# A change to a kernel

A Trainium2 kernel in Tile. Each change is traced through the code before it is run; then its result is given, and at the end why.

## The inputs

From the reference program:

~~~python
kernel_name = 'mk_cond_resid_d4_seqx_r4_c012d0'
~~~

The reference program's inputs, by name, type and shape:

~~~text
x: float32 [64, 64, 512]
itok_B_0_15: int32 [64]
itok_B_0_6: int32 [64]
itok_Bx257_0_4111: int32 [64, 257]
itok_B_37_3939: int32 [64]
itok_B_0_7: int32 [64]
fside_8xS_0: float32 [8, 64]
L0_cond_W: float32 [16, 512, 512]
L0_cond_b: float32 [16, 512]
L1_cond_W: float32 [512, 512]
L1_cond_A: float32 [8, 16, 512]
L1_cond_Bm: float32 [8, 512, 16]
L1_cond_scalings: float32 [8]
L2_cond_Wq: float32 [512, 512]
L2_cond_Wk: float32 [256, 512]
L2_cond_Wv: float32 [256, 512]
L2_cond_Wo: float32 [512, 512]
L2_cond_q_norm_scale: float32 [64]
L2_cond_k_norm_scale: float32 [64]
L2_cond_k_blocks: float32 [4112, 4, 16, 64]
L2_cond_v_blocks: float32 [4112, 4, 16, 64]
L3_cond_weights: float32 [8, 64, 64]
~~~

## The kernel

This version passes the check below. Parts that the changes do not touch are left out, as marked.

~~~python
from contextlib import ExitStack
import numpy as np
import concourse.bacc as bacc
import concourse.bass as bass
import concourse.tile as tile
from concourse import mybir
from concourse._compat import with_exitstack
from concourse.bass_utils import run_bass_kernel_spmd
from concourse.masks import make_identity
F32 = mybir.dt.float32
I32 = mybir.dt.int32
AF = mybir.ActivationFunctionType
ALU = mybir.AluOpType
AX = mybir.AxisListType
PSUM = bass.MemoryType.PSUM
DRAM = bass.MemoryType.DRAM
B, T, D = 64, 64, 512
NTOK = B * T
KC = D // 128
E = 16
NA, RANK = 8, 16
H, G, HD = 8, 4, 64
BLOCK, NBLK, WINDOW = 16, 257, 256
HALF = HD // 2
EPS = 1e-6
THETA = 10000.0
SCALE = 256.0 ** -0.5
NSUB = 8
NR = (WINDOW - 1 + T + BLOCK - 1 + BLOCK - 1) // BLOCK
NW = (T + BLOCK - 1 + BLOCK - 1) // BLOCK
NPOS = WINDOW + T
NM = 2 * WINDOW + T
NEG = -1.0e30
JOLD = (WINDOW - 1 + BLOCK - 1) // BLOCK + 1
OLD = B * JOLD * BLOCK
GROUPS = [1, 1, 2] + [4] * 7
NG = len(GROUPS)
T0 = [sum(GROUPS[:g]) for g in range(NG)]
LATE = 8
NT = NTOK // 128
PI = float(np.pi)
def bc(ap, shape):
    return ap.to_broadcast(list(shape))
@with_exitstack
def body(ctx: ExitStack, tc: tile.TileContext, a: dict, out: bass.AP):
    nc = tc.nc
    V, S, P, TE = nc.vector, nc.scalar, nc.gpsimd, nc.tensor
    dram = ctx.enter_context(tc.tile_pool(name="dram", bufs=1, space=DRAM))
    kvd = dram.tile([OLD + NTOK, 2 * G * HD], F32, name="kvd")
    x2d = dram.tile([NTOK, D], F32, name="x2d")
    maskd = dram.tile([128, NM], F32, name="maskd")
    qTd = dram.tile([NT * 128, 2 * 2 * 2 * T], F32, name="qTd")
# ... lines 53 to 55 left out
    const = ctx.enter_context(tc.tile_pool(name="const", bufs=1))
    ident = const.tile([128, 128], F32, name="ident")
    idxn = const.tile([128, 2, B], I32, name="idxn")
    idxh = const.tile([128, NT], I32, name="idxh")
    tok1 = const.tile([1, 4, B], I32, name="tok1")
    cut = const.tile([1, B], I32, name="cut")
    cidx = const.tile([128, JOLD, BLOCK // 4], I32, name="cidx")
    eye2 = const.tile([128, 64], F32, name="eye2")
    late = ctx.enter_context(tc.tile_pool(name="late", bufs=1))
    wq = late.tile([128, KC, D], F32, name="wq")
    gain = late.tile([128, 2, 2, HALF], F32, name="gain")
    gsw = late.tile([128, 2, 2, HALF], F32, name="gsw")
    epst = late.tile([128, 1], F32, name="epst")
    ring = ctx.enter_context(tc.tile_pool(name="ring", bufs=7, space=PSUM))
    pyp = ctx.enter_context(tc.tile_pool(name="pyp", bufs=1, space=PSUM))
    def bank(name):
        return ring.tile([128, 512], F32, tag="ring", name=name)
    x2s, qrs, trig = {}, {}, {}
    def gains(kind, i, pool, X):
        cg = pool.tile([128, HD], F32, name=f"cg{kind}", bufs=2 if kind else LATE)
        sg = pool.tile([128, HD], F32, name=f"sg{kind}", bufs=2 if kind else LATE)
        for t, gn, tr in ((cg, gain, "cos"), (sg, gsw, "sin")):
            X.tensor_tensor(
                t.rearrange("p (h f) -> p h f", h=2), gn[:, kind],
                bc(trig[tr, i // 8][:, i % 8 : i % 8 + 1, :], [128, 2, HALF]), ALU.mult,
            )
        return cg, sg
    def turned(ps, n, to, pool, X, kind, cg, sg):
        psv = ps[:, : n * HD].rearrange("p (h d) -> p h d", d=HD)
        sq = pool.tile([128, n, HD], F32, name=f"sq{kind}", bufs=2)
        S.activation(sq, psv, AF.Square)
        ss = pool.tile([128, n], F32, name=f"ss{kind}", bufs=2)
        V.tensor_reduce(ss, sq, AX.X, ALU.add)
        S.activation(ss, ss, AF.Sqrt, bias=epst, scale=1.0 / HD)
        yield
        rs = pool.tile([128, n], F32, name=f"rs{kind}")
        V.reciprocal(rs, ss)
        qn = pool.tile([128, n, HD], F32, name=f"qn{kind}", bufs=2)
        V.tensor_tensor(qn, psv, bc(rs[:, :, None], [128, n, HD]), ALU.mult)
        yield
        t2 = sq
        for f in range(2):
            fs, of = slice(f * HALF, (f + 1) * HALF), slice((1 - f) * HALF, (2 - f) * HALF)
            V.tensor_tensor(t2[:, :, fs], qn[:, :, of], bc(sg[:, None, fs], [128, n, HALF]), ALU.mult)
        V.tensor_tensor(qn, qn, bc(cg[:, None, :], [128, n, HD]), ALU.mult)
        X.tensor_tensor(to, qn, t2, ALU.add)
    def product(i, w, name, pool=None):
        ps = pool.tile([128, 512], F32, name="py") if pool else bank(name)
        for c in range(KC):
            TE.matmul(ps, x2s[i][:, c, :], w[:, c, :], start=c == 0, stop=c == KC - 1)
        return ps
    def parts_q(i, pq, X, cs=None):
        qr = late.tile([128, H, HD], F32, name="qr", bufs=2)
        qrs[i] = qr.rearrange("p h d -> p (h d)")
        return turned(pq, H, qr, late, X, 0, *(cs or gains(0, i, late, X)))
    def copies(to, pool, ahead):
        waiting = []
        to = to.rearrange("(p j q r) d -> p j q (r d)", p=128, q=BLOCK // 4, r=2)
        for j in range(JOLD):
            for q in range(BLOCK // 4):
                st = pool.tile([128, 2 * 2 * G * HD], F32, name="st", tag="st")
                P.indirect_dma_start(
                    out=st, out_offset=None, in_=a["kvc"].rearrange("(n r) d -> n (r d)", r=2),
                    in_offset=bass.IndirectOffsetOnAxis(ap=cidx[:, j, q : q + 1], axis=0),
                )
                waiting.append((to[:, j, q], st))
                if len(waiting) > ahead:
                    nc.sync.dma_start(*waiting.pop(0))
                yield
        for w in waiting:
            nc.sync.dma_start(*w)
    def run(parts):
        for _ in parts:
            pass
    def turn_q(i, pool=late):
        qrf = qrs.pop(i)
        pqt = bank("pqt")
        for c in range(KC):
            TE.transpose(pqt[:, c * 128 : (c + 1) * 128], qrf[:, c * 128 : (c + 1) * 128], ident)
        qT = pool.tile([128, 2, 2, 2, T], F32, name="qTs", bufs=2 if pool is late else 4)
        for gp in range(2):
            S.copy(
                qT[:, gp].rearrange("p b h t -> p h b t"),
                pqt[:, gp * 256 : (gp + 1) * 256].rearrange("p (h b t) -> p h b t", h=2, b=2),
            )
        nc.sync.dma_start(
            qTd[i * 128 : (i + 1) * 128, :], qT.rearrange("p g b h t -> p (g b h t)")
        )
    with ExitStack() as pa:
        wp = pa.enter_context(tc.tile_pool(name="wp", bufs=4))
        xp = pa.enter_context(tc.tile_pool(name="xp", bufs=5))
        wk = pa.enter_context(tc.tile_pool(name="wk", bufs=1))
        x1p = pa.enter_context(tc.tile_pool(name="x1p", bufs=8))
        wts = pa.enter_context(tc.tile_pool(name="wts", bufs=1))
        ab = pa.enter_context(tc.tile_pool(name="ab", bufs=2))
        su = pa.enter_context(tc.tile_pool(name="su", bufs=1))
        tt = pa.enter_context(tc.tile_pool(name="tt", bufs=1))
        op = pa.enter_context(tc.tile_pool(name="op", bufs=5))
        nc.sync.dma_start(tok1.rearrange("p k b -> p (k b)"), a["toks"])
        idcol = su.tile([B, 1], I32, name="idcol")
        nc.scalar.dma_start(idcol, a["toks"][:, 0:B].rearrange("o b -> b o"))
        toki = su.tile([128, 4, B], I32, name="toki")
        nc.scalar.dma_start(toki.rearrange("p k b -> p (k b)"), a["toks"].partition_broadcast(128))
        invf = su.tile([128, HALF], F32, name="invf")
        nc.scalar.dma_start(invf, a["invf"].partition_broadcast(128))
        nc.scalar.dma_start(
            gain.rearrange("p k h f -> p (k h f)"), a["gains"].partition_broadcast(128)
        )
        make_identity(nc, ident)
        pidx = su.tile([128, 1], I32, name="pidx")
        P.iota(pidx, pattern=[[0, 1]], base=0, channel_multiplier=1)
        brow = su.tile([B, D], F32, name="brow", tag="valp")
        P.indirect_dma_start(
            out=brow, out_offset=None, in_=a["b0"],
            in_offset=bass.IndirectOffsetOnAxis(ap=idcol[:, 0:1], axis=0),
        )
        xs, w0s, x1s, s0s = {}, {}, {}, {}
        def load_x(i):
            xs[i] = xp.tile([128, KC, 128], F32, name="xt")
            nc.sync.dma_start(xs[i].rearrange("p c t -> p (c t)"), a["xT"][i * 128 : (i + 1) * 128, :])
        def load_w0(i, parts=1, queues=(nc.sync, nc.sync)):
            w0s[i] = []
            for b, queue in zip((2 * i, 2 * i + 1), queues):
                w = wp.tile([128, KC, D], F32, name="w")
                r = queue.value_load(tok1[0:1, 0, b : b + 1], min_val=0, max_val=E - 1)
                for n in range(parts):
                    cs = slice(n * KC // parts, (n + 1) * KC // parts)
                    queue.dma_start(
                        w[:, cs], a["W0"][bass.ds(r, 1)].rearrange("a (c p) o -> p (a c) o", p=128)[:, cs]
                    )
                w0s[i].append(w)
        def load_next(i):
            if i + 2 < NT:
                load_x(i + 2)
                load_w0(i + 2)
        def layer0(i, bias=True):
            p0 = bank("p0")
            for c in range(KC):
                for h in range(2):
                    hs = slice(h * T, (h + 1) * T)
                    TE.matmul(p0[hs, :], xs[i][:, c, hs], w0s[i][h][:, c, :], start=c == 0, stop=c == KC - 1)
            w0s.pop(i)
            s0 = s0s[i] = wk.tile([128, D], F32, name="s0")
            S.copy(s0, p0)
            if bias:
                add_bias(i)
        def add_bias(i):
            x1 = x1s[i] = x1p.tile([128, KC, 128], F32, name="x1")
            for c in range(KC):
                P.tensor_tensor(
                    x1[:, c, :].rearrange("p (b t) -> p b t", t=T),
                    xs[i][:, c, :].rearrange("p (b t) -> p b t", t=T),
                    bc(biasT[:, c, 2 * i : 2 * i + 2, None], [128, 2, T]), ALU.add,
                )
            xs.pop(i)
        def turn0(i):
            x1 = x1s[i]
            s0 = s0s.pop(i)
            pt = bank("pt")
            for c in range(KC):
                TE.transpose(pt[:, c * 128 : (c + 1) * 128], s0[:, c * 128 : (c + 1) * 128], ident)
            V.tensor_tensor(x1, pt.rearrange("p (c t) -> p c t", c=KC), x1, ALU.add)
        w1 = wts.tile([128, KC, D], F32, name="w1")
        wkv = wts.tile([128, KC, D], F32, name="wkv")
        def load_weight(t, name):
            nc.sync.dma_start(t, a[name].rearrange("(c p) f -> p c f", p=128))
        aos, bos = {}, {}
        def load_a(o, qs=range(8)):
            if o not in aos:
                aos[o] = ab.tile([128, 4, 2 * RANK, KC], F32, name="ao")
            ao = aos[o]
            for q in qs:
                b = 8 * o + q
                r = nc.sync.value_load(tok1[0:1, 1, b : b + 1], min_val=0, max_val=NA - 1)
                nc.sync.dma_start(
                    ao[:, q // 2, q % 2 * RANK : (q % 2 + 1) * RANK].rearrange("p r c -> p (r c)"),
                    a["aT"][bass.ds(r, 1)].rearrange("a p f -> p (a f)"),
                )
        def load_b(o):
            bo = ab.tile([128, D + 1], F32, name="bo")
            P.indirect_dma_start(
                out=bo, out_offset=None, in_=a["bmT"],
                in_offset=bass.IndirectOffsetOnAxis(ap=idxb[:, o : o + 1], axis=0),
            )
            bos[o] = bo
        def scale_b(o):
            V.tensor_scalar(bos[o][:, :D], bos[o][:, :D], bos[o][:, D:], None, ALU.mult)
        load_x(0)
        load_w0(0, KC, (nc.sync, nc.scalar))
        load_weight(w1, "w1T")
        load_a(0, range(2))
        load_x(1)
        load_w0(1)
        load_a(0, range(2, 4))
        load_weight(wkv, "wkvT")
        kvi = su.tile([128, 1], I32, name="kvi")
        tabi = su.tile([128, NBLK], I32, name="tabi")
        for h in range(2):
            hs = slice(h * B, (h + 1) * B)
            nc.scalar.dma_start(kvi[hs], a["toks"][:, 3 * B :].rearrange("o b -> b o"))
            nc.scalar.dma_start(tabi[hs], a["tab"])
        pidxf = su.tile([128, 1], F32, name="pidxf")
        V.tensor_copy(pidxf, pidx)
        p64 = su.tile([128, 1], I32, name="p64")
        V.tensor_scalar(p64, pidx, 63, None, ALU.bitwise_and)
        p64f = su.tile([128, 1], F32, name="p64f")
        V.tensor_copy(p64f, p64)
        pos = su.tile([128, NT], F32, name="pos")
        for h in range(2):
            hs = slice(h * 64, (h + 1) * 64)
            V.tensor_scalar(pos[hs], toki[hs, 3, h::2], p64f[hs], None, ALU.add)
        p16 = su.tile([128, 1], I32, name="p16")
        V.tensor_scalar(p16, pidx, 4, None, ALU.logical_shift_right)
        p16f = su.tile([128, 1], F32, name="p16f")
        V.tensor_copy(p16f, p16)
        r16 = su.tile([128, 1], I32, name="r16")
        V.tensor_scalar(r16, pidx, 15, None, ALU.bitwise_and)
        r16f = su.tile([128, 1], F32, name="r16f")
        V.tensor_copy(r16f, r16)
        mine = su.tile([128, 8], F32, name="mine")
        P.iota(mine, pattern=[[1, 8]], base=0, channel_multiplier=0, allow_small_or_imprecise_dtypes=True)
        V.tensor_scalar(mine, mine, p16f, None, ALU.is_equal)
        adf = su.tile([128, 8, 8], F32, name="adf")
        V.tensor_copy(adf.rearrange("p o q -> p (o q)"), toki[:, 1, :])
        V.tensor_tensor(adf, adf, bc(mine[:, None, :], [128, 8, 8]), ALU.mult)
        ado = su.tile([128, 8], F32, name="ado")
        V.tensor_reduce(ado, adf, AX.X, ALU.add)
        idxb = su.tile([128, 8], I32, name="idxb")
        V.tensor_scalar(idxb, ado, float(RANK), r16f, ALU.mult, ALU.add)
        load_b(0)
        own2 = su.tile([128, 2], F32, name="own2")
        odd = su.tile([128, 1], I32, name="odd")
# ... lines 288 to 290 left out
        def rotation(o):
            sh = [128, 8, HALF]
            lo, hi = 8 * o, 8 * o + 8
            def tmp(name, dt=F32):
                t = tt.tile([128, NBLK], dt, name=name, tag=name)
                return t[:, : 8 * HALF].rearrange("p (n f) -> p n f", f=HALF)
            ang = tmp("ang")
            V.tensor_tensor(
                ang, bc(pos[:, lo:hi, None], sh), bc(invf[:, None, :], sh), ALU.mult
            )
            C1 = 6.28125
            C2 = 2.0 * np.pi - C1
            for name, turn, shift in (("sin", 0.0, 0.0), ("cos", 0.25, 0.5 * PI)):
                r = trig[name, o] = late.tile(sh, F32, name=name, bufs=2)
                ni = tmp("ni", I32)
                V.tensor_scalar(ni, ang, 1.0 / (2.0 * np.pi), turn, ALU.mult, ALU.add)
                nf = tmp("nf")
                V.tensor_copy(nf, ni)
                V.scalar_tensor_tensor(r, nf, -C1, ang, ALU.mult, ALU.add)
                V.scalar_tensor_tensor(r, nf, -float(C2), r, ALU.mult, ALU.add)
                if shift:
                    V.tensor_scalar(r, r, shift, None, ALU.add)
                yield
                for cmp, edge, by in ((ALU.is_gt, PI, -2.0 * PI), (ALU.is_lt, -PI, 2.0 * PI)):
                    V.tensor_scalar(nf, r, edge, by, cmp, ALU.mult)
                    V.tensor_tensor(r, r, nf, ALU.add)
                V.tensor_scalar(r, r, 3.1415925, -3.1415925, ALU.min, ALU.max)
                yield
                S.activation(r, r, AF.Sin)
        def scalars():
            V.tensor_scalar(gain, gain, 1.0, None, ALU.add)
            V.tensor_scalar(gain[:, 0], gain[:, 0], SCALE, None, ALU.mult)
            V.tensor_scalar(gsw[:, :, 0, :], gain[:, :, 1, :], -1.0, None, ALU.mult)
            V.tensor_copy(gsw[:, :, 1, :], gain[:, :, 0, :])
            V.memset(epst, EPS)
            V.tensor_tensor(eye2, ident[:, :64], ident[:, 64:], ALU.add)
            scale_b(0)
        io = su.tile([128, NBLK], F32, name="io")
        P.iota(io, pattern=[[1, NBLK]], base=0, channel_multiplier=0,
               allow_small_or_imprecise_dtypes=True)
        io16 = su.tile([128, BLOCK], F32, name="io16")
        P.iota(io16, pattern=[[1, BLOCK]], base=0, channel_multiplier=0,
               allow_small_or_imprecise_dtypes=True)
        oldr = su.tile([128, 3, B], F32, name="old")
        P.iota(oldr, pattern=[[0, 3], [JOLD * BLOCK // 2, B]], base=0, channel_multiplier=0,
               allow_small_or_imprecise_dtypes=True)
        half4 = su.tile([128, BLOCK // 4], F32, name="half4")
        for h in range(2):
            P.iota(half4[h * B : (h + 1) * B], pattern=[[1, BLOCK // 4]], base=h * BLOCK // 4, channel_multiplier=0,
                   allow_small_or_imprecise_dtypes=True)
        hb = B // 2
        tb = su.tile([128, hb], F32, name="tb")
        P.iota(tb, pattern=[[T, hb]], base=1, channel_multiplier=0, allow_small_or_imprecise_dtypes=True)
        def windows():
            ipos = su.tile([128, 3], F32, name="ipos")
            V.tensor_copy(ipos[:, 0:1], pidxf)
            V.tensor_scalar(ipos[:, 1:2], pidx, 128.0, None, ALU.add)
            V.tensor_scalar(ipos[:, 2:3], p64f, 256.0, None, ALU.add)
            V.tensor_scalar(cut, tok1[:, 3, :], -1.0, WINDOW - 1.0, ALU.mult, ALU.add)
            V.tensor_scalar(cut, cut, 0.0, None, ALU.max)
            s0 = su.tile([128, 1], I32, name="s0")
            V.tensor_scalar(s0, kvi, -(WINDOW - 1.0), 0.0, ALU.add, ALU.max)
            s1 = su.tile([128, 1], I32, name="s1")
            V.tensor_scalar(s1, s0, 4, None, ALU.arith_shift_right)
            sf = su.tile([128, 1], F32, name="sf")
            V.tensor_copy(sf, s1)
            so = su.tile([128, 1], I32, name="so")
            V.tensor_scalar(so, s0, BLOCK - 1, None, ALU.bitwise_and)
            bits = su.tile([128, 4], I32, name="bits")
            bitf = su.tile([128, 4], F32, name="bitf")
# ... lines 361 to 365 left out
            w0 = su.tile([128, 1], I32, name="w0")
            V.tensor_scalar(w0, kvi, 4, None, ALU.arith_shift_right)
            wf = su.tile([128, 1], F32, name="wf")
            V.tensor_copy(wf, w0)
            oi = su.tile([128, 1], I32, name="oi")
            V.tensor_scalar(oi, kvi, BLOCK - 1, None, ALU.bitwise_and)
            stat = su.tile([128, NW + 2], F32, name="stat")
            V.tensor_copy(stat[:, NW : NW + 1], oi)
            V.tensor_copy(stat[:, NW + 1 :], so)
            tabf = tt.tile([128, NBLK], F32, name="tabf", tag="tabf")
            V.tensor_copy(tabf, tabi)
            rel = tt.tile([128, NBLK], F32, name="rel", tag="rel")
            wt = su.tile([128, NR], F32, name="wt")
            pick = tt.tile([128, NBLK], F32, name="pick", tag="pick")
# ... lines 380 to 388 left out
            V.scalar_tensor_tensor(
                cidx, bc(wt[:, :JOLD, None], [128, JOLD, BLOCK // 4]), BLOCK / 2.0,
                bc(half4[:, None, :], [128, JOLD, BLOCK // 4]), ALU.mult, ALU.add,
            )
            yield
            ns = NW + 2
            diag = su.tile([B, B, ns], F32, name="diag", tag="big")
            V.tensor_tensor(
                diag, bc(ident[:B, :B, None], [B, B, ns]), bc(stat[:B, None, :], [B, B, ns]), ALU.mult
            )
            ones = su.tile([B, 128], F32, name="ones")
# ... lines 400 to 405 left out
            wo_b = su.tile([128, B], F32, name="wo_b")
            V.tensor_copy(wo_b, psv[:, :, NW + 1])
            nf = NW - 2
            wep = su.tile([128, hb, 2], F32, name="wep")
            wem = su.tile([128, hb, nf], F32, name="wem")
            off = su.tile([128, hb], F32, name="off")
# ... lines 412 to 418 left out
            basm = su.tile([128, hb, nf], F32, name="basm")
# ... lines 420 to 423 left out
            valp = su.tile([128, BLOCK, hb, 2], F32, name="valp", tag="valp")
            both = su.tile([128, 2, BLOCK, hb], F32, name="both", tag="big")
# ... lines 426 to 434 left out
            own = su.tile([128, NR, BLOCK], F32, name="own")
# ... lines 436 to 439 left out
            hit = su.tile([128, BLOCK, 2 * hb], F32, name="hit", tag="big")
            for j in range(NR):
                V.scalar_tensor_tensor(
                    hit, bc(wepf[:, None, :], [128, BLOCK, 2 * hb]), wt[:, j : j + 1], valf,
                    ALU.is_equal, ALU.mult,
                )
                V.tensor_reduce(own[:, j, :], hit, AX.X, ALU.max)
                yield
            mid = su.tile([128, NR], F32, name="mid")
            jn = NR // 3
            for j0 in range(0, NR, jn):
                sm = [128, jn, nf * hb]
                hm = hit.rearrange("p o e -> p (o e)")[:, : jn * nf * hb].rearrange("p (j e) -> p j e", j=jn)
                V.tensor_tensor(hm, bc(wt[:, j0 : j0 + jn, None], sm), bc(wemf[:, None, :], sm), ALU.is_equal)
                V.tensor_tensor(hm, hm, bc(basf[:, None, :], sm), ALU.mult)
                V.tensor_reduce(mid[:, j0 : j0 + jn], hm, AX.X, ALU.max)
                yield
            so = [128, NR, BLOCK]
            full = hit.rearrange("p o e -> p (o e)")[:, : NR * BLOCK].rearrange("p (j o) -> p j o", o=BLOCK)
            V.tensor_tensor(full, bc(mid[:, :, None], so), bc(io16[:, None, :], so), ALU.add)
            V.scalar_tensor_tensor(full, bc(mid[:, :, None], so), 0.0, full, ALU.is_gt, ALU.mult)
            V.tensor_tensor(own, own, full, ALU.max)
            own = own.rearrange("p j o -> p (j o)")
# ... lines 463 to 473 left out
            half2 = su.tile([128, 128], F32, name="half2")
            for h in range(2):
                V.tensor_copy(half2[:, h * 64 : (h + 1) * 64], own[:, 256:NPOS])
            row = su.tile([128, 3, B], I32, name="row")
            for c in range(3):
                V.tensor_scalar(
                    row[:, c, :], wo_b, ipos[:, c : c + 1], JOLD * BLOCK - 1.0, ALU.add, ALU.min
                )
            yield
            part = su.tile([128, 3, B], I32, name="part")
            pfl = su.tile([128, 3, B], F32, name="pfl")
# ... lines 485 to 488 left out
            ):
                V.tensor_scalar(part, row, *ops)
                V.tensor_copy(pfl, part)
                V.scalar_tensor_tensor(oldr, pfl, by, oldr, ALU.mult, ALU.add)
            yield
            for c in range(3):
                yield
                po = bank("pow")
                TE.transpose(po[:, :128], own[:, c * 128 : (c + 1) * 128] if c < 2 else half2, ident)
                oh = su.tile([128, B], F32, name="oh")
                om = su.tile([128, B], F32, name="om")
# ... lines 500 to 505 left out
                if c < 2:
                    V.tensor_tensor(idxn[:, c, :], om, oh, ALU.add)
                else:
                    for h in range(2):
                        hs = slice(h * 64, (h + 1) * 64)
                        V.tensor_tensor(idxh[hs], om[hs, h::2], oh[hs, h::2], ALU.add)
        x2ns = {}
        bg, old, turns, asked, made = windows(), copies(kvd[:OLD], op, 3), {}, [], []
        def layer1(tiles):
            o = tiles[0] // 4
            ps = slice(32 * (tiles[0] % 4), 32 * (tiles[-1] % 4) + 32)
            pxa = bank("pxa")
            for c in range(KC):
                for i in tiles:
                    j = i % 4
                    TE.matmul(
                        pxa[32 * j : 32 * j + 32, :128], aos[o][:, j, :, c], x1s[i][:, c, :],
                        start=c == 0, stop=c == KC - 1,
                    )
            xa = wk.tile([128, 2, T], F32, name="xa", bufs=2)
            V.tensor_tensor(
                xa[ps], pxa[ps, :128].rearrange("p (b t) -> p b t", t=T), bc(own2[ps, :, None], [ps.stop - ps.start, 2, T]),
                ALU.mult,
            )
            if tiles[0] % 4 == 0 and o:
                scale_b(o)
            p1 = {}
            for i in tiles:
                p1[i] = bank("p1")
                for c in range(KC):
                    TE.matmul(p1[i], x1s[i][:, c, :], w1[:, c, :], start=c == 0, stop=False)
                x1s.pop(i)
                if i > 3:
                    next(bg, None)
                    next(old, None)
            for i in tiles:
                js = slice(32 * (i % 4), 32 * (i % 4) + 32)
                TE.matmul(
                    p1[i], xa[js].rearrange("p b t -> p (b t)"), bos[o][js, :D], start=False, stop=True
                )
            for i in tiles:
                x2n = x2ns[i] = wk.tile([128, D], F32, name="x2n", bufs=4)
                S.copy(x2n, p1[i])
                nc.sync.dma_start(x2d[i * 128 : (i + 1) * 128, :], x2n)
        def turn_x2(i):
            x2n, pt = x2ns.pop(i), bank("px2")
            for c in range(KC):
                TE.transpose(pt[:, c * 128 : (c + 1) * 128], x2n[:, c * 128 : (c + 1) * 128], ident)
            x2 = x2s[i] = late.tile([128, KC, 128], F32, name="x2", bufs=LATE)
            S.copy(x2.rearrange("p c t -> p (c t)"), pt)
        def keep_kv(i, pk, X):
            kvn = wk.tile([128, 2 * G * HD], F32, name="kvn", bufs=2)
            to = kvn[:, : G * HD].rearrange("p (h d) -> p h d", d=HD)
            run(turned(pk, G, to, wk, X, 1, *gains(1, i, wk, P)))
            S.copy(kvn[:, G * HD :], pk[:, G * HD :])
            nc.sync.dma_start(kvd[OLD + i * 128 : OLD + (i + 1) * 128], kvn)
        scalars()
        biasT = su.tile([128, KC, B], F32, name="biasT")
        layer0(0, False)
        pb = bank("pb")
        for c in range(KC):
            TE.transpose(pb[:, c * B : (c + 1) * B], brow[:, c * 128 : (c + 1) * 128], ident[:B, :B])
        S.copy(biasT.rearrange("p c b -> p (c b)"), pb[:, : KC * B])
        add_bias(0)
        turn0(0)
        load_next(0)
        load_weight(wq, "wqT")
        load_a(0, range(4, 8))
        for c in range(KC):
            cs = slice(c * 128, (c + 1) * 128)
            V.tensor_tensor(w1[:, c, cs], w1[:, c, cs], ident, ALU.add)
        def far():
            um = su.tile([128, NM], F32, name="um")
            for h in range(2):
                P.iota(um[h * 64 : (h + 1) * 64], pattern=[[1, NM]], base=0, channel_multiplier=-1,
                       allow_small_or_imprecise_dtypes=True)
            V.tensor_scalar(um, um, -0.5 * (WINDOW - 1), None, ALU.add)
            V.tensor_tensor(um, um, um, ALU.mult)
            V.tensor_scalar(um, um, 0.25 * WINDOW * WINDOW, NEG, ALU.is_gt, ALU.mult)
            nc.sync.dma_start(maskd, um)
        tiles = [list(range(t, t + n)) for t, n in zip(T0, GROUPS)]
        def other(i):
            next(bg, None)
            next(bg, None)
            o = (i + 2) // 8
            if 0 < o < NT // 8 and i <= 8 * o + 2:
                next(turns.setdefault(o, rotation(o)), None)
            if i > 3:
                for _ in range(2 - i % 2):
                    next(old, None)
        for g in range(NG - 1):
            layer1(tiles[g])
            if g == 0:
                run(rotation(0))
            elif g == 1:
                far()
            n, m = len(tiles[g]), len(tiles[g + 1])
            for k in range(m):
                i0, i = tiles[g + 1][k], tiles[g][k * n // m] if (k + 1) % (m // n) == 0 else None
                layer0(i0)
                load_next(i0)
                other(i0)
                if i0 % 4 == 1 and i0 // 4 + 1 < NT // 4:
                    load_a(i0 // 4 + 1)
                    load_b(i0 // 4 + 1)
                if i is not None:
                    turn_x2(i)
                q = asked.pop() if asked and i is not None else None
                if q is not None:
                    pq = product(q, wq, "pq")
                turn0(i0)
                if q is not None:
                    run(parts_q(q, pq, P))
                    made.append(q)
                if i is not None:
                    keep_kv(i, product(i, wkv, "pk"), P)
                    if i < NT - LATE:
                        asked.append(i)
                    if len(made) > 1:
                        turn_q(made.pop(0))
        layer1(tiles[-1])
        i = NT - LATE
        run(parts_q(i, product(i, wq, "pq"), P))
        made.append(i)
        cs = {i: gains(0, i, late, P) for i in range(NT - LATE + 1, NT)}
        while len(made) > 1:
            turn_q(made.pop(0))
        for i in tiles[-1]:
            turn_x2(i)
        for i in tiles[-1]:
            keep_kv(i, product(i, wkv, "pk"), V if i == NT - 1 else P)
            next(old, None)
            next(bg, None)
        turn_q(made.pop(0))
        for rest in (bg, old, *turns.values()):
            assert next(rest, "done") == "done"
    kvp = ctx.enter_context(tc.tile_pool(name="kvp", bufs=4))
    bp = ctx.enter_context(tc.tile_pool(name="bp", bufs=2))
    kvs, kTs, mbs, prs, mxs, pTs, oTs, qTs, pairs, x3s = {}, {}, {}, {}, {}, {}, {}, {}, {}, {}
    def load_kv(i):
        kv = kvs[i] = kvp.tile([128, 5, 2 * G * HD], F32, name="kv")
        for n in range(5):
            at = idxn[:, n % 2, 2 * i + n // 2 :][:, :1] if n < 4 else idxh[:, i : i + 1]
            P.indirect_dma_start(
                out=kv[:, n, :], out_offset=None, in_=kvd,
                in_offset=bass.IndirectOffsetOnAxis(ap=at, axis=0),
            )
    def after_scores(i):
        seen = bp.tile([1, 1], F32, name="seen")
        P.tensor_copy(seen, mxs[i][0][0:1, 1, 1:2])
    def load_q(i, queue=nc.sync):
        qT = qTs[i] = bp.tile([128, 2, 2, 2, T], F32, name="qT", bufs=4)
        queue.dma_start(
            qT.rearrange("p g b h t -> p (g b h t)"), qTd[i * 128 : (i + 1) * 128, :]
        )
    def load_mask(i):
        mb = mbs[i] = bp.tile([128, 2, NPOS], F32, name="mb", bufs=3)
        for h in range(2):
            r = nc.sync.value_load(cut[0:1, 2 * i + h : 2 * i + h + 1], min_val=0, max_val=WINDOW - 1)
            if h == 0:
                nc.sync.dma_start(mb[:, 0, :], maskd[:, bass.ds(r, NPOS)])
            else:
                nc.sync.dma_start(mb[:, 1, T:], maskd[:, bass.ds(r, WINDOW)])
                nc.sync.dma_start(mb[:, 1, :T], maskd[:, WINDOW:][:, bass.ds(r, T)])
    def load_pair(i):
        x2n = bp.tile([128, D], F32, name="x2r", bufs=3)
        nc.sync.dma_start(x2n, x2d[i * 128 : (i + 1) * 128, :])
        w3 = bp.tile([128, T + 1], F32, name="w3", bufs=5)
        for h in range(2):
            hs, os_ = slice(h * T, (h + 1) * T), slice((1 - h) * T, (2 - h) * T)
            r = nc.sync.value_load(tok1[0:1, 2, 2 * i + h : 2 * i + h + 1], min_val=0, max_val=NSUB - 1)
            w = a["w3b"][bass.ds(r, 1)].rearrange("a c f -> (a c) f")
            if i % 2 == 0 or i == NT - 1:
                nc.sync.dma_start(w3[hs], w)
            else:
                nc.sync.dma_start(w3[hs, :T], w[:, :T])
                nc.sync.dma_start(w3[os_, T:], w[:, T:])
        pairs[i] = (x2n, w3)
    def add_one(i):
        w3 = pairs[i][1]
        P.tensor_tensor(w3[:, :T], w3[:, :T], eye2, ALU.add)
    def keys(i):
        kv = kvs[i]
        kT = kTs[i] = bp.tile([128, 2, 2 * NPOS], F32, name="kT")
        for gp in range(2):
            pk = bank("pkt")
            for n, c in enumerate((0, 1, 4)):
                TE.transpose(pk[:, n * 128 : (n + 1) * 128], kv[:, c, gp * 128 : (gp + 1) * 128], ident)
            S.copy(kT[:, gp, :384], pk[:, :384])
        pk = bank("pkt")
        for gp in range(2):
            for c in range(2):
                n = 2 * gp + c
                TE.transpose(pk[:, n * 128 : (n + 1) * 128], kv[:, 2 + c, gp * 128 : (gp + 1) * 128], ident)
        S.copy(kT[:, :, 384:], pk.rearrange("p (g n) -> p g n", g=2))
    def scores(i):
        kT, mb, qT = kTs.pop(i), mbs.pop(i), qTs.pop(i)
        pr = bp.tile([128, G, 2 * NPOS], F32, name="pr")
        mxs[i] = [bp.tile([128, 2, 2], F32, name=f"mx{gp}") for gp in range(2)]
        sm = bp.tile([128, G, 2], F32, name="sm")
# ... lines 706 to 725 left out
    def normalise(i, gp):
        pr, sm = prs[i]
        gs = slice(2 * gp, 2 * gp + 2)
        V.reciprocal(sm[:, gs], sm[:, gs])
        for g in (2 * gp, 2 * gp + 1):
            for b2 in range(2):
                p = pr[:, g, b2 * NPOS : (b2 + 1) * NPOS]
                V.tensor_scalar(p, p, sm[:, g, b2 : b2 + 1], None, ALU.mult)
    def turn(i):
        pr, _ = prs.pop(i)
        pT = pTs[i] = bp.tile([128, G + 1, 512], F32, name="pT")
        for g in range(G):
            pt = bank("ppt")
            for n, at in enumerate((0, 128, 384, 512)):
                TE.transpose(pt[:, n * 128 : (n + 1) * 128], pr[:, g, at : at + 128], ident)
            (S.copy if g % 2 else V.tensor_copy)(pT[:, g, :], pt)
        pt = bank("ppt")
        for g in range(G):
            TE.transpose(pt[:, g * 128 : (g + 1) * 128], pr[:, g, 256:384], ident)
        S.copy(pT[:, G, :], pt)
    def attend(i):
        kv, pT = kvs.pop(i), pTs.pop(i)
        oT = oTs[i] = bp.tile([128, KC, 2, T], F32, name="oT")
        po = [bank("po") for _ in range(2)]
        def product(b2, g, rows, n, c, m, start, stop):
            gp, g2 = divmod(g, 2)
            TE.matmul(
                po[b2][g2 * 64 : (g2 + 1) * 64, gp * 128 : (gp + 1) * 128],
                kv[rows, n, (G + g) * HD : (G + g + 1) * HD], pT[rows, c, m * 128 : (m + 1) * 128],
                start=start, stop=stop,
            )
# ... lines 757 to 768 left out
    def project(i, ring=False, parts=1):
        py, oT = bank("py") if ring else pyp.tile([128, 512], F32, name="py"), oTs.pop(i)
        x3 = x3s[i] = bp.tile([128, D], F32, name="x3", bufs=4)
# ... lines 772 to 781 left out
    def last(i):
# ... lines 783 to 789 left out
        for k in range(2):
            x3s.pop(i + k)
            w3 = pairs.pop(i + k)[1]
            res = bp.tile([128, D], F32, name="res", bufs=3)
# ... lines 794 to 800 left out
    def last_one(i, parts):
        x3, w3 = x3s.pop(i), pairs.pop(i)[1]
        for p in range(parts):
            fs = slice(p * D // parts, (p + 1) * D // parts)
            pz = bank("pz")
            for h in range(2):
                hs = slice(h * T, (h + 1) * T)
                TE.matmul(pz[hs, fs], w3[hs, :T], x3[hs, fs], start=True, stop=True)
            res = bp.tile([128, D], F32, name="res", bufs=3)
            S.activation(res[:, fs], pz[:, fs], AF.Identity, bias=w3[:, T:])
            nc.sync.dma_start(out[i * 128 : (i + 1) * 128, fs], res[:, fs])
# ... lines 812 to 815 left out
    parts = {}
# ... lines 817 to 820 left out
        parts[i] = parts_q(i, pq, V, cs[i])
# ... lines 822 to 829 left out
    wo = bp.tile([128, KC, D], F32, name="wo", bufs=1)
# ... lines 831 to 859 left out
        elif s in (2, 3):
# ... lines 861 to 882 left out
):
    n = np.asarray
    def heads(w):
        return n(w).reshape(2, 2, 2, HD, D).transpose(0, 2, 1, 3, 4).reshape(D, D)
    def rows(kv):
        return n(kv).transpose(0, 2, 1, 3).reshape(-1, G * HD)
# ... lines 889 to 913 left out
    for name, v in arrays.items():
        v = np.ascontiguousarray(v)
        in_map[f"in_{name}"] = v
        aps[name] = nc.dram_tensor(f"in_{name}", v.shape, mybir.dt.from_np(v.dtype), kind="ExternalInput").ap()
    out = nc.dram_tensor("out_0", (NTOK, D), F32, kind="ExternalOutput").ap()
# ... lines 919 to 923 left out
~~~

## The check

Each version is built for the chip and then run in the instruction-level simulator with its race detector on. The run must end, and the outputs must be finite and agree with the reference within bounds. A version can fail by a data race, a semaphore race, a deadlock, NaN or inf, wrong values, a read of memory that it has not written, or a refusal by the build. The simulator fills memory that was never written with NaN and refuses most reads of bytes that still belong to an earlier tile. Tile gives a tile its slot at its first write; tiles of one tag take their slots in the order in which the code first writes them, while other ready work may be reordered; a deadlock over slots is found when the kernel is built.

## Change 1, to the kernel above

~~~diff
--- before.py
+++ after.py
@@ -152,18 +152,25 @@
         tt = pa.enter_context(tc.tile_pool(name="tt", bufs=1))
         op = pa.enter_context(tc.tile_pool(name="op", bufs=5))
         nc.sync.dma_start(tok1.rearrange("p k b -> p (k b)"), a["toks"])
-        idcol = su.tile([B, 1], I32, name="idcol")
-        nc.scalar.dma_start(idcol, a["toks"][:, 0:B].rearrange("o b -> b o"))
-        toki = su.tile([128, 4, B], I32, name="toki")
-        nc.scalar.dma_start(toki.rearrange("p k b -> p (k b)"), a["toks"].partition_broadcast(128))
-        invf = su.tile([128, HALF], F32, name="invf")
-        nc.scalar.dma_start(invf, a["invf"].partition_broadcast(128))
-        nc.scalar.dma_start(
-            gain.rearrange("p k h f -> p (k h f)"), a["gains"].partition_broadcast(128)
-        )
         make_identity(nc, ident)
         pidx = su.tile([128, 1], I32, name="pidx")
         P.iota(pidx, pattern=[[0, 1]], base=0, channel_multiplier=1)
+        one = su.tile([1, 128], F32, name="one")
+        V.memset(one, 1.0)
+        tokf = su.tile([1, 4, B], F32, name="tokf")
+        V.tensor_copy(tokf, tok1)
+        ptok = bank("ptok")
+        TE.matmul(ptok[:B, 4 * B : 4 * B + 1], tokf[:, 0, :], one[:, :1], start=True, stop=True)
+        for h in range(2):
+            TE.matmul(
+                ptok[h * B : (h + 1) * B, 4 * B + 1 : 4 * B + 2], tokf[:, 3, :], one[:, :1], start=True, stop=True
+            )
+        TE.matmul(ptok[:, : 4 * B], one, tokf.rearrange("p k b -> p (k b)"), start=True, stop=True)
+        toki = ptok[:, : 4 * B].rearrange("p (k b) -> p k b", k=4)
+        idcol = su.tile([B, 1], I32, name="idcol")
+        V.tensor_copy(idcol, ptok[:B, 4 * B : 4 * B + 1])
+        kvi = su.tile([128, 1], I32, name="kvi")
+        V.tensor_copy(kvi, ptok[:, 4 * B + 1 : 4 * B + 2])
         brow = su.tile([B, D], F32, name="brow", tag="valp")
         P.indirect_dma_start(
             out=brow, out_offset=None, in_=a["b0"],
@@ -174,16 +181,19 @@
             xs[i] = xp.tile([128, KC, 128], F32, name="xt")
             nc.sync.dma_start(xs[i].rearrange("p c t -> p (c t)"), a["xT"][i * 128 : (i + 1) * 128, :])
         def load_w0(i, parts=1, queues=(nc.sync, nc.sync)):
-            w0s[i] = []
-            for b, queue in zip((2 * i, 2 * i + 1), queues):
-                w = wp.tile([128, KC, D], F32, name="w")
-                r = queue.value_load(tok1[0:1, 0, b : b + 1], min_val=0, max_val=E - 1)
-                for n in range(parts):
-                    cs = slice(n * KC // parts, (n + 1) * KC // parts)
-                    queue.dma_start(
-                        w[:, cs], a["W0"][bass.ds(r, 1)].rearrange("a (c p) o -> p (a c) o", p=128)[:, cs]
+            w0s[i] = [wp.tile([128, KC, D], F32, name="w") for _ in range(2)]
+            def row(h):
+                b = 2 * i + h
+                return queues[h].value_load(tok1[0:1, 0, b : b + 1], min_val=0, max_val=E - 1)
+            first = [row(h) for h in range(2)] if parts > 1 else []
+            for n in range(parts):
+                cs = slice(n * KC // parts, (n + 1) * KC // parts)
+                for h in range(2):
+                    r = first[h] if first else row(h)
+                    queues[h].dma_start(
+                        w0s[i][h][:, cs],
+                        a["W0"][bass.ds(r, 1)].rearrange("a (c p) o -> p (a c) o", p=128)[:, cs],
                     )
-                w0s[i].append(w)
         def load_next(i):
             if i + 2 < NT:
                 load_x(i + 2)
@@ -191,11 +201,13 @@
         def layer0(i, bias=True):
             p0 = bank("p0")
             for c in range(KC):
+                if c == KC - 1 and not bias:
+                    turn_bias()
                 for h in range(2):
                     hs = slice(h * T, (h + 1) * T)
                     TE.matmul(p0[hs, :], xs[i][:, c, hs], w0s[i][h][:, c, :], start=c == 0, stop=c == KC - 1)
             w0s.pop(i)
-            s0 = s0s[i] = wk.tile([128, D], F32, name="s0")
+            s0 = s0s[i] = wk.tile([128, D], F32, name="s0", bufs=2)
             S.copy(s0, p0)
             if bias:
                 add_bias(i)
@@ -208,13 +220,17 @@
                     bc(biasT[:, c, 2 * i : 2 * i + 2, None], [128, 2, T]), ALU.add,
                 )
             xs.pop(i)
-        def turn0(i):
+        def turn0(i, parts=1):
             x1 = x1s[i]
             s0 = s0s.pop(i)
             pt = bank("pt")
-            for c in range(KC):
-                TE.transpose(pt[:, c * 128 : (c + 1) * 128], s0[:, c * 128 : (c + 1) * 128], ident)
-            V.tensor_tensor(x1, pt.rearrange("p (c t) -> p c t", c=KC), x1, ALU.add)
+            for n in range(parts):
+                lo, hi = n * KC // parts, (n + 1) * KC // parts
+                for c in range(lo, hi):
+                    TE.transpose(pt[:, c * 128 : (c + 1) * 128], s0[:, c * 128 : (c + 1) * 128], ident)
+                V.tensor_tensor(
+                    x1[:, lo:hi], pt[:, lo * 128 : hi * 128].rearrange("p (c t) -> p c t", t=128), x1[:, lo:hi], ALU.add
+                )
         w1 = wts.tile([128, KC, D], F32, name="w1")
         wkv = wts.tile([128, KC, D], F32, name="wkv")
         def load_weight(t, name):
@@ -248,12 +264,12 @@
         load_w0(1)
         load_a(0, range(2, 4))
         load_weight(wkv, "wkvT")
-        kvi = su.tile([128, 1], I32, name="kvi")
+        invf = su.tile([128, HALF], F32, name="invf")
+        nc.sync.dma_start(invf, a["invf"].partition_broadcast(128))
+        nc.sync.dma_start(gain.rearrange("p k h f -> p (k h f)"), a["gains"].partition_broadcast(128))
         tabi = su.tile([128, NBLK], I32, name="tabi")
         for h in range(2):
-            hs = slice(h * B, (h + 1) * B)
-            nc.scalar.dma_start(kvi[hs], a["toks"][:, 3 * B :].rearrange("o b -> b o"))
-            nc.scalar.dma_start(tabi[hs], a["tab"])
+            nc.sync.dma_start(tabi[h * B : (h + 1) * B], a["tab"])
         pidxf = su.tile([128, 1], F32, name="pidxf")
         V.tensor_copy(pidxf, pidx)
         p64 = su.tile([128, 1], I32, name="p64")
@@ -276,8 +292,9 @@
         P.iota(mine, pattern=[[1, 8]], base=0, channel_multiplier=0, allow_small_or_imprecise_dtypes=True)
         V.tensor_scalar(mine, mine, p16f, None, ALU.is_equal)
         adf = su.tile([128, 8, 8], F32, name="adf")
-        V.tensor_copy(adf.rearrange("p o q -> p (o q)"), toki[:, 1, :])
-        V.tensor_tensor(adf, adf, bc(mine[:, None, :], [128, 8, 8]), ALU.mult)
+        V.tensor_tensor(
+            adf, toki[:, 1, :].rearrange("p (o q) -> p o q", q=8), bc(mine[:, None, :], [128, 8, 8]), ALU.mult
+        )
         ado = su.tile([128, 8], F32, name="ado")
         V.tensor_reduce(ado, adf, AX.X, ALU.add)
         idxb = su.tile([128, 8], I32, name="idxb")
@@ -322,9 +339,9 @@
             V.tensor_scalar(gain[:, 0], gain[:, 0], SCALE, None, ALU.mult)
             V.tensor_scalar(gsw[:, :, 0, :], gain[:, :, 1, :], -1.0, None, ALU.mult)
             V.tensor_copy(gsw[:, :, 1, :], gain[:, :, 0, :])
-            V.memset(epst, EPS)
-            V.tensor_tensor(eye2, ident[:, :64], ident[:, 64:], ALU.add)
-            scale_b(0)
+        V.memset(epst, EPS)
+        V.tensor_tensor(eye2, ident[:, :64], ident[:, 64:], ALU.add)
+        scale_b(0)
         io = su.tile([128, NBLK], F32, name="io")
         P.iota(io, pattern=[[1, NBLK]], base=0, channel_multiplier=0,
                allow_small_or_imprecise_dtypes=True)
@@ -511,6 +528,7 @@
                         V.tensor_tensor(idxh[hs], om[hs, h::2], oh[hs, h::2], ALU.add)
         x2ns = {}
         bg, old, turns, asked, made = windows(), copies(kvd[:OLD], op, 3), {}, [], []
+        held = []
         def layer1(tiles):
             o = tiles[0] // 4
             ps = slice(32 * (tiles[0] % 4), 32 * (tiles[-1] % 4) + 32)
@@ -559,15 +577,15 @@
             run(turned(pk, G, to, wk, X, 1, *gains(1, i, wk, P)))
             S.copy(kvn[:, G * HD :], pk[:, G * HD :])
             nc.sync.dma_start(kvd[OLD + i * 128 : OLD + (i + 1) * 128], kvn)
-        scalars()
         biasT = su.tile([128, KC, B], F32, name="biasT")
+        def turn_bias():
+            pb = bank("pb")
+            for c in range(KC):
+                TE.transpose(pb[:, c * B : (c + 1) * B], brow[:, c * 128 : (c + 1) * 128], ident[:B, :B])
+            S.copy(biasT.rearrange("p c b -> p (c b)"), pb[:, : KC * B])
         layer0(0, False)
-        pb = bank("pb")
-        for c in range(KC):
-            TE.transpose(pb[:, c * B : (c + 1) * B], brow[:, c * 128 : (c + 1) * 128], ident[:B, :B])
-        S.copy(biasT.rearrange("p c b -> p (c b)"), pb[:, : KC * B])
         add_bias(0)
-        turn0(0)
+        turn0(0, 2)
         load_next(0)
         load_weight(wq, "wqT")
         load_a(0, range(4, 8))
@@ -585,8 +603,8 @@
             nc.sync.dma_start(maskd, um)
         tiles = [list(range(t, t + n)) for t, n in zip(T0, GROUPS)]
         def other(i):
-            next(bg, None)
-            next(bg, None)
+            for _ in range(0 if i == 1 else 4 if i == 2 else 2):
+                next(bg, None)
             o = (i + 2) // 8
             if 0 < o < NT // 8 and i <= 8 * o + 2:
                 next(turns.setdefault(o, rotation(o)), None)
@@ -595,9 +613,7 @@
                     next(old, None)
         for g in range(NG - 1):
             layer1(tiles[g])
-            if g == 0:
-                run(rotation(0))
-            elif g == 1:
+            if g == 1:
                 far()
             n, m = len(tiles[g]), len(tiles[g + 1])
             for k in range(m):
@@ -608,21 +624,27 @@
                 if i0 % 4 == 1 and i0 // 4 + 1 < NT // 4:
                     load_a(i0 // 4 + 1)
                     load_b(i0 // 4 + 1)
-                if i is not None:
-                    turn_x2(i)
-                q = asked.pop() if asked and i is not None else None
+                if i is None:
+                    held.append(i0)
+                    continue
+                turn_x2(i)
+                if held:
+                    turn0(held.pop())
+                q = asked.pop() if asked else None
                 if q is not None:
                     pq = product(q, wq, "pq")
                 turn0(i0)
+                if g == 0:
+                    scalars()
+                    run(rotation(0))
                 if q is not None:
                     run(parts_q(q, pq, P))
                     made.append(q)
-                if i is not None:
-                    keep_kv(i, product(i, wkv, "pk"), P)
-                    if i < NT - LATE:
-                        asked.append(i)
-                    if len(made) > 1:
-                        turn_q(made.pop(0))
+                keep_kv(i, product(i, wkv, "pk"), P)
+                if i < NT - LATE:
+                    asked.append(i)
+                if len(made) > 1:
+                    turn_q(made.pop(0))
         layer1(tiles[-1])
         i = NT - LATE
         run(parts_q(i, product(i, wq, "pq"), P))
~~~

### Trace

1. The diff, hunk by hunk:
   - Prologue: the DMA loads of `idcol`, `toki`, `invf`, `gain` go. New `one`, `tokf` (su), PSUM tile `ptok` (tag ring, one bank), four matmuls; `toki` becomes a PSUM view; `idcol` and `kvi` are copied from `ptok`.
   - `load_w0`: both `w` tiles are created first and the chunks alternate.
   - `layer0`: `turn_bias()` runs before the last c; `s0` gets bufs=2. `turn0` gets `parts`.
   - `invf`, `gain`, `tabi` load on sync; the old `kvi` goes. `adf` reads `toki` directly.
   - `epst`, `eye2`, `scale_b(0)` leave `scalars()`, which now runs in the g == 0 trip with `rotation(0)`.
   - `held`; the counts in `other`; `continue` for trips without an `i`.

2. `ptok` shapes. lhsT `tokf[:, 0, :]` is [1, 64] and rhs `one[:, :1]` is [1, 1], so the output is 64 x 1 at column 256. Two more write column 257, on partitions 0-63 and 64-127. The last has lhsT [1, 128] and rhs [1, 256], output [128, 256] in columns 0-255. Column 257 ends below 512, so one bank holds it all. Contraction over one partition copies each token value to every output partition. Output bases 0 and 64 are legal column positions.

3. Do four `start=True` matmuls in one bank damage each other? The Trainium skill's PSUM page says a first matmul clears the written bits of bank and quadrant, not the data. Each group here is a single matmul to its own columns, or in column 257 its own partitions; nothing accumulates later. All four outputs keep their values.

4. Readers of `ptok`. `idcol` takes `[:B, 256]` and `kvi` takes `[:, 257]`; both columns are fully written on the partitions read. The copies convert fp32 to I32, exact for these small integers. Does the fp32 PE path hold integers? `windows()` already passes its row values through `TE.transpose(po...)` into index tiles. The operand here is an id times 1.0 in fp32 with one product, so there is no sum to round.

5. `toki` as PSUM. `pos[hs]` is [64, 32] and `toki[hs, 3, h::2]` is [64, 32], with the scalar `p64f[hs]` in SBUF. `adf` has `toki[:, 1, :]` as [128, 8, 8] with `mine` in SBUF: one PSUM input, which VectorE allows. No printed Pool instruction or DMA touches it. Lines 288-290 are left out, as are parts of `windows`; any use of `toki` there is not visible.

6. Could `ptok` starve the ring? It takes one of 7 slots. Its printed readers are `idcol`, `kvi`, `pos`, `adf`, all early V work needing only `pidx`, `mine` and the matmuls. None waits for a ring tile, so the slot frees; `p0`, `pb`, `pt` have six others anyway.

7. `load_w0(0, KC, (sync, scalar))`: `first` is two registers, one per queue. n = 0..3 each issue h = 0 on sync and h = 1 on scalar with that queue's own register. With parts=1, `first` is empty and `row(h)` precedes each DMA, as before. Slices for KC = 4 are 0:1 to 3:4. Tag `w` still gets h = 0, then h = 1: trip 0 takes two slots, trip 1 two more, trip 2 waits for `w0s[0]`'s matmuls, which do not depend on it.

8. `turn_bias` inside `layer0(0, False)`: it and `biasT` are defined before the call. At c = 3 TE transposes `brow` into `pb`, a bank other than `p0`, so `p0`'s open accumulation keeps its bits. `brow` needs `idcol`, which needs `ptok`: no cycle. ACT then copies `biasT`, then `s0`; `add_bias(0)` follows and reads a written `biasT`. `valp` shares the tag of `brow`, whose last reader is here, before `windows` starts.

9. `turn0(0, 2)`: n = 0 transposes c = 0, 1 and adds columns 0-255 to `x1[:, 0:2]`; n = 1 does c = 2, 3 and columns 256-511. TE writes to `pt` while V may read its other half? Tile serializes two engines on one bank of a tensor, so the second transposes wait for the first add.

10. Moved constants. `scale_b(0)` follows `load_b(0)`. `eye2` follows `make_identity`. `gain` and `invf` are written by sync DMAs before `scalars()` and `rotation(0)` are traced. In g = 0, n = m = 1, k = 0: i0 = 1, i = 0, so no `continue`; `turn0(1)`, `scalars()`, `rotation(0)`, then `keep_kv(0)`, the first `gains` caller. `gsw` and `trig["cos", 0]` are written by then, and `epst` earlier.

11. `held`. g = 1: n = 1, m = 2, so k = 0 holds tile 2; k = 1 has i = 1, turns 2, then 3. g = 2: n = 2, m = 4: k = 0 holds 4; k = 1 has i = tiles[2][0] = 2, turning 4 and 5; k = 2 holds 6; k = 3 has i = tiles[2][1] = 3, turning 6 and 7. From g = 3 to the last trip the ratio is 1 and nothing is held. Every x1 is complete before its `layer1`. Two `s0` live at once, tiles 2 and 3, fit bufs=2; tile 4's copy takes the slot freed by `turn0(2)`, already traced.

12. Does the shift in `other` let `copies` read an unwritten `cidx`? The first `next(old)` is in `other(4)`. Before: 2+2+2+2 = 8 steps of `bg`; now 0+4+2+2 = 8. The total is also unchanged, so the final `next(rest, "done")` assertions are unaffected.

13. `x1` slots: at most 4 + 4 = 8 live, as allocation still happens in `add_bias` and `pop` in `layer1`. `load_a`, `load_b` and `load_next` stand before the `continue`, so held trips do not lose them.

14. Space per partition: `s0` adds 2048; `one` 512 and `tokf` 1024 replace `toki`'s 1024. Growth is 2560 bytes. Printed tiles, in bytes: const 2960, late about 50,300, wp 32,768, xp 10,240, wk about 22,600 after, x1p and wts 16,384 each, ab 8200, op 20,480, tt 6168, su about 24,100. The sum is about 210,600 against about 208 KiB. The printed tiles fit with some 2.2 KiB spare; tiles in left-out lines could consume that, so a total cannot be formed and some risk stays.

15. Weighing: no ordering, shape or written-bytes fault is found. The riskiest new access is `toki` in PSUM with I32 readers turned fp32; the full-width matmul into `ptok[:, : 4 * B]` closes it, and the single PSUM operand keeps it legal. The remaining doubt is SBUF space, a build refusal. The forecast is that the version passes.

Verdict before the run: it passes the check (chance of passing: 81 in 100).

### Result

The version passed the check. It also gave the right result on a Trainium2 chip.

## Why change 1 passed

A near version read memory that it had not written, or went out of bounds:

~~~text
RuntimeError: Attempt to read data for sbuf tensor cidx_71 (id: 11) accessed memory that's uninitialized
~~~

From that version to this one:

~~~diff
--- before.py
+++ after.py
@@ -604,6 +604,5 @@
         tiles = [list(range(t, t + n)) for t, n in zip(T0, GROUPS)]
         def other(i):
-            if i > 1:
-                next(bg, None)
+            for _ in range(0 if i == 1 else 4 if i == 2 else 2):
                 next(bg, None)
             o = (i + 2) // 8
~~~

The version is most exposed at the pairing of two generators. `copies` reads `cidx[:, j, q : q + 1]` at its first `next(old)`, which comes in `other(4)` because of `if i > 3`; `windows` must have written `cidx` by then. `layer1` gives no earlier advances, since its `next(bg, None)` also needs `i > 3`.

In the passing kernel, `other(1)` to `other(4)` advance `bg` by 2+2+2+2 = 8 before that read. Here `range(0 if i == 1 else 4 if i == 2 else 2)` gives 0+4+2+2 = 8: the steps taken from tile 1 are repaid at tile 2.

The near version gave 0+2+2+2 = 6, because `if i > 1:` dropped both advances of `other(1)` and nothing repaid them. Its message names `cidx` as uninitialized. So the write falls in the seventh or eighth advance, although no `yield` before it is printed: they stand in left-out lines of `windows`. With six, the code traces the indirect DMA ahead of the write, and there is no earlier write to order it after. This rule comes from the code and the message: the trace order of the two generators decides whether the read has a writer.

The trace in hindsight. Step 12 decided it: "0+4+2+2 = 8" against the old 8, which needs no knowledge of the unseen yields. Step 2 has one false sentence: "copies each token value to every output partition" holds only for the [128, 256] product. In columns 256 and 257 the operand `tokf` is stationary, so output partition b (in column 257 also partition 64 + b) receives token b alone, which is what `idcol` and `kvi` need.

Steps 5 and 14 rested partly on left-out lines. The result settles both doubts: no unseen use of `toki` breaks the build, and SBUF space suffices. The other recounted numbers stand, including 2560 bytes of growth.

To carry over. When a change moves advances of a background generator between trips, add up the advances made before the first read of what it produces, not just the total over the run, and compare that sum with the passing kernel.
